# A change to a kernel

A Trainium2 kernel in raw Bass. Each change is traced through the code before it is run; then its result is given, and at the end why.

## The inputs

From the reference program:

~~~python
kernel_name = 'mk_gnn_resnorm_d1_gnn_r8_1a9384'
_drawn_inputs = setup_inputs
def setup_inputs(seed: int=0):
    np.random.seed(seed)
    _w = jnp.asarray
    def _rec_inputs():
        import jax
        import jax.numpy as jnp
        _gk = jax.random.key(seed)
        x = -0.0006008 + 1.001 * jax.random.normal(jax.random.fold_in(_gk, 1), (6250, 128), jnp.float32)
        _s = jax.random.randint(jax.random.fold_in(_gk, 2), (50000,), 0, 6250, jnp.int32)
        _d = jax.random.randint(jax.random.fold_in(_gk, 3), (50000,), 0, 6250, jnp.int32)
        _loop = jnp.arange(6250, dtype=jnp.int32)
        src = jnp.concatenate([_s, _d, _loop])
        dst = jnp.concatenate([_d, _s, _loop])
        _o = jnp.argsort(dst, stable=True)
        src = src[_o]
        dst = dst[_o]
        edge_attr_128 = 0.000167468 + 1.0002 * jax.random.normal(jax.random.fold_in(_gk, 11), (106250, 128), jnp.float32)
        return (x, src, dst, edge_attr_128)
    x, src, dst, edge_attr_128 = _rec_inputs()
    def _L0_gnn_setup():
        import jax, jax.numpy as jnp
        import numpy as np
        N_NODES = 2500
        N_EDGES = 40000
        D = 128
        LN_EPS = 1e-05
        key = jax.random.key(seed)
        k1, k2, k3, k4 = jax.random.split(key, 4)
        x = jax.random.normal(k1, (N_NODES, D), dtype=jnp.float32)
        edge_index = jax.random.randint(k2, (2, N_EDGES), 0, N_NODES, dtype=jnp.int64)
        edge_attr = jax.random.normal(k3, (N_EDGES, D), dtype=jnp.float32)
        W = jax.random.normal(k4, (3 * D, D), dtype=jnp.float32) / np.sqrt(3 * D)
        b = jnp.zeros((D,), dtype=jnp.float32)
        gamma = jnp.ones((D,), dtype=jnp.float32)
        beta = jnp.zeros((D,), dtype=jnp.float32)
        return {'x': x, 'edge_index': edge_index, 'edge_attr': edge_attr, 'W': W, 'b': b, 'gamma': gamma, 'beta': beta}
    _L0_gnn_all = _L0_gnn_setup()
    _L0_gnn_in = {k: v for k, v in _L0_gnn_all.items() if k in ('W', 'b', 'gamma', 'beta')}
    del _L0_gnn_all
    return {'x': x, 'src': src, 'dst': dst, 'edge_attr_128': edge_attr_128, 'L0_gnn_W': _L0_gnn_in['W'], 'L0_gnn_b': _L0_gnn_in['b'], 'L0_gnn_gamma': _L0_gnn_in['gamma'], 'L0_gnn_beta': _L0_gnn_in['beta']}
def setup_inputs(seed=0):
    import zlib
    import numpy as np
    out = dict(_drawn_inputs(seed))
    spreads = {'L0_gnn_b': (0.0, 0.1), 'L0_gnn_gamma': (1.0, 0.2), 'L0_gnn_beta': (0.0, 0.1)}
    factors = {}
    for name, (base, spread) in spreads.items():
        noise = np.random.default_rng([zlib.crc32(name.encode()), seed]).standard_normal(out[name].shape)
        drawn = base * np.exp(spread * noise) if base else spread * noise
        out[name] = jnp.asarray(drawn.astype(out[name].dtype))
    for name, factor in factors.items():
        out[name] = (out[name] * factor).astype(out[name].dtype)
    return out
~~~

## The kernel

This version passes the check below. Parts that the changes do not touch are left out, as marked.

~~~python
from contextlib import ExitStack
import concourse.bass as bass
from concourse import mybir
ALU = mybir.AluOpType
ACT = mybir.ActivationFunctionType
AX = mybir.AxisListType
F32 = mybir.dt.float32
BF16 = mybir.dt.bfloat16
I32 = mybir.dt.int32
P = 128
D = 128
TILES = 4
GROUP = TILES * P
RUN = GROUP // 2
ZW = D + 4
EPS = 1e-5
C_ID, C_ROW, C_TRI, C_IOTA, C_RUN, C_END = 0, P, 2 * P, 3 * P, 3 * P + 1, 3 * P + 5
def constants():
    import numpy as np
    c = np.zeros((P, C_END), np.float32)
    p = np.arange(P)
    c[:, C_ID:C_ID + P] = np.eye(P)
    c[:, C_ROW:C_ROW + P] = p[None, :] + 1
    c[:, C_TRI:C_TRI + P] = p[:, None] < p[None, :]
    c[:, C_IOTA] = p
    c[:, C_RUN:C_RUN + 4] = p[:, None] + P * np.arange(4)[None, :]
    return c
def gnn_kernel(nc, x, src, dst, edge, W, b, gamma, beta, consts, out):
    N, E = x.shape[0], edge.shape[0]
    BLOCKS = -(-N // P)
    LASTN = N - (BLOCKS - 1) * P
    PAIRS = -(-E // (2 * GROUP))
    NPAD = P * BLOCKS
    WIN_MAX = NPAD - P
    LASTE = E - (PAIRS - 1) * 2 * GROUP
    TAIL = LASTE - GROUP
    RUNS = (PAIRS * 2 * GROUP + BLOCKS * (RUN - 1)) // RUN
    RUNS += -RUNS % 16
    QUADS = PAIRS // 2
    OCTS = RUNS // 16
    CLEAR = RUNS
    ZROWS = (RUNS + 1 + BLOCKS) * RUN
    CH = 7
    CHUNKS = BLOCKS // CH
    assert 0 < TAIL <= GROUP and 2 < PAIRS <= P and BLOCKS == CH * CHUNKS and CHUNKS == 7 and RUNS <= 4 * P
    assert PAIRS % 2 == 0
    TN = 2 * TILES * PAIRS
    xb_rows = nc.dram_tensor("xb_rows", [NPAD, D], F32, kind="Internal").ap()
    sorted_rows = nc.dram_tensor("sorted_rows", [ZROWS, ZW], F32, kind="Internal").ap()
    with ExitStack() as ctx:
        def sb(name, shape, dt=F32):
            return ctx.enter_context(nc.sbuf_tensor(name, shape, dt))
        def ps(name, shape, dt=F32):
            return ctx.enter_context(nc.psum_tensor(name, shape, dt))
        def sem(name):
            return ctx.enter_context(nc.semaphore(name))
        con = sb("con", [P, C_END])
# ... lines 58 to 61 left out
        total = sb("total", [P, BLOCKS, D])
        xa = sb("xa", [P, BLOCKS, D])
        sched = sb("sched", [1, 2, 4 * P], I32)
        wmean = sb("wmean", [P, 4])
        bias2 = sb("bias2", [P, 2, D])
        ones = sb("ones", [P, P])
        ones_h = sb("ones_h", [P, P], BF16)
        tri_h = sb("tri_h", [P, P], BF16)
        ident_h = sb("ident_h", [P, P], BF16)
        early = xa[:].rearrange("p b d -> p (b d)")
        ids_i = early[:, 0:4 * GROUP].bitcast(I32).rearrange("p (n e) -> p n e", n=2)
        ids_f = early[:, 4 * GROUP:8 * GROUP].rearrange("p (n e) -> p n e", n=2)
        diag = early[:, 8 * GROUP:8 * GROUP + 6 * P].rearrange("p (n s k) -> p n s k", n=3, s=2)
        low_c = early[:, 8 * GROUP + 6 * P:8 * GROUP + 6 * P + TN].bitcast(I32).rearrange("p (q s k) -> p q s k", s=2, k=TILES)
        low_h = sb("low_h", [P, 2 * GROUP], BF16)
        high_h = sb("high_h", [P, 2 * GROUP], BF16)
        src_i = sb("src_i", [P, PAIRS, 2, TILES], I32)
        dst_i = sb("dst_i", [P, PAIRS, 2, TILES], I32)
        place = sb("place", [P, PAIRS, 2, TILES])
        block_h = sb("block_h", [P, TN], BF16)
        member = sb("member", [P, BLOCKS, TN], BF16)
        span = sb("span", [P, 4, 2])
        win_f = sb("win_f", [P, PAIRS, 2])
        win_i = sb("win_i", [P, 2 * PAIRS], I32)
        flags = sb("flags", [P, 2, 2 * PAIRS + 4], I32)
        count_f = sb("count_f", [P, BLOCKS])
        count_i = sb("count_i", [P, 2, BLOCKS], I32)
        runs = sb("runs", [P, BLOCKS])
        ends = sb("ends", [P, BLOCKS])
        past_end = sb("past_end", [P, 4, BLOCKS])
        run_cols = sb("run_cols", [P, 3, 4])
        fill_a = sb("fill_a", [P, BLOCKS])
        fill_b = sb("fill_b", [P, BLOCKS])
        fill_i = sb("fill_i", [P, BLOCKS], I32)
        clear = sb("clear", [P, 2 * ZW])
        work = sb("work", [P, 4 * CH * D])
        x_now = work[:, 0:2 * CH * D].rearrange("p (s j d) -> p s j d", s=2, d=D)
        xb_now = work[:, 2 * CH * D:4 * CH * D].rearrange("p (s j d) -> p s j d", s=2, d=D)
        xT = sb("xT", [P, 2, TILES, P])
        ea = work[:, 0 * GROUP:2 * GROUP].rearrange("p (s k d) -> p s k d", s=2, k=TILES)
        eaT = work[:, 2 * GROUP:4 * GROUP].rearrange("p (s k d) -> p s k d", s=2, k=TILES)
# ... lines 103 to 105 left out
        zrow = sb("zrow", [P, 4, TILES, ZW])
# ... lines 107 to 126 left out
        pD = ps("pD", [P, GROUP])
        pH = [ps(f"pH{s}", [P, TILES, D]) for s in range(2)]
        pM = ps("pM", [P, TILES, D])
        pS = ps("pS", [P, GROUP])
        pR = ps("pR", [P, GROUP])
        pX = ps("pX", [P, TILES, P])
# ... lines 133 to 137 left out
        ident = con[:, C_ID:C_ID + P]
# ... lines 139 to 143 left out
        total_in = sem("total_in")
        ids_in = sem("ids_in")
        pads_set = sem("pads_set")
        clear_set = sem("clear_set")
# ... lines 148 to 152 left out
        spans_spread = sem("spans_spread")
        windows_ready = sem("windows_ready")
        members_ready = sem("members_ready")
        counted = sem("counted")
        runs_found = sem("runs_found")
        runs_turned = sem("runs_turned")
        sched_ready = sem("sched_ready")
        filled = sem("filled")
        x_turned = sem("x_turned")
        xT_copied = sem("xT_copied")
        node_done = [sem(f"node_done{i}") for i in range(4)]
        node_kept = [sem(f"node_kept{i}") for i in range(4)]
        xb_out = [sem(f"xb_out{s}") for s in range(2)]
        ea_in = [sem(f"ea_in{s}") for s in range(2)]
        window_in = [sem(f"window_in{s}") for s in range(2)]
# ... lines 168 to 201 left out
        stored = [sem(f"stored{s}") for s in range(2)]
        def past(at, n):
            return not isinstance(at, int) or at >= n
        def run_quads(eng, step, load=None):
            def four(q):
                if load:
                    load(q)
                for s in range(4):
                    step(q, s)
            four(0)
            with eng.Fori(1, QUADS - 1) as q:
                four(q)
            four(QUADS - 1)
        def run_octs(eng, step, load=None):
            def eight(q):
                for s in range(8):
                    if load and s % 4 == 0:
                        load(2 * q + s // 4)
                    step(q, s)
            eight(0)
            with eng.Fori(1, OCTS - 1) as q:
                eight(q)
            eight(OCTS - 1)
        def shift(q, s, n, steps, width):
            at, slot = (s + n) // width, (s + n) % width
            if isinstance(q, int):
                return (q + at, slot) if 0 <= q + at < steps else None
            return (q if at == 0 else q + at), slot
        def registers(eng, name, n):
            regs = [eng.alloc_register(f"{name}{i}") for i in range(n)]
            def load(table, at, most):
                eng.load(regs, table[0:1, bass.ds(at, n)])
                return [eng.snap(reg, min_val=0, max_val=most) for reg in regs]
            return load
        def run_chunks(eng, step):
            step(0, 0)
            step(1, 1)
            with eng.Fori(1, CHUNKS // 2) as i:
                step(2 * i, 0)
                step(2 * i + 1, 1)
            step(CHUNKS - 1, 0)
        BATCHES = ((0, TILES), (TILES, CH))
        BANKS = ((0, 2), (2, 4), (4, 6), (6, 7))
        node_bank = (pS[:], pD[:], pM[:].rearrange("p k d -> p (k d)"), pT[:].rearrange("p k j -> p (k j)"))
        def column(table, q, s):
            return table[:, bass.ds(2 * q + s // 2, 1), s % 2, :].rearrange("p a k -> p (a k)")
        block = ctx.enter_context(nc.Block())
        @block.sync
        def _(sp):
            sp.dma_start(con[:], consts).then_inc(con_in, 16)
            sp.dma_start(w[:], W.rearrange("(c k) n -> k c n", k=P)).then_inc(small_in, 16)
            for row, to in ((b, bias2[:, 0, :]), (gamma, gamma_b[:]), (beta, beta_b[:])):
                sp.dma_start(to, row.rearrange("(a d) -> a d", a=1).to_broadcast([P, D])).then_inc(small_in, 16)
            sp.wait_ge(pads_set, 1)
            full = PAIRS - 1
            for n, ids in enumerate((src, dst)):
# ... lines 258 to 262 left out
            for c in range(CHUNKS):
                slot, b0 = c % 2, c * CH
                if c >= 2:
                    sp.wait_ge(x_turned, 2 * (c - 1))
                whole = min(CH, BLOCKS - 1 - b0)
                sp.dma_start(x_now[:, slot, 0:whole, :], x[b0 * P:(b0 + whole) * P, :].rearrange("(j p) d -> p j d", p=P)
                             ).then_inc(x_in[slot], 32 if whole == CH else 16)
                if whole < CH:
                    sp.dma_start(x_now[0:LASTN, slot, whole, :], x[(b0 + whole) * P:N, :]).then_inc(x_in[slot], 16)
            sp.wait_ge(pads_set, 2)
            sp.dma_start(total[:, 0:BLOCKS - 1, :], x[0:(BLOCKS - 1) * P, :].rearrange("(j p) d -> p j d", p=P)
                         ).then_inc(total_in, 16)
            sp.dma_start(total[0:LASTN, BLOCKS - 1, :], x[(BLOCKS - 1) * P:N, :]).then_inc(total_in, 16)
            sp.wait_ge(clear_set, 1)
            sp.dma_start(sorted_rows[CLEAR * RUN:(CLEAR + 1) * RUN, :].rearrange("(p k) d -> p (k d)", p=P), clear[:]
                         ).then_inc(filled, 16)
            sp.wait_ge(sched_ready, 1)
            with sp.Fori(0, BLOCKS) as i:
                at = sp.value_load(fill_i[0:1, bass.ds(i, 1)], min_val=0, max_val=ZROWS - RUN)
                sp.dma_start(sorted_rows[bass.ds(at, RUN), :].rearrange("(p k) d -> p (k d)", p=P), clear[:]
                             ).then_inc(filled, 16)
            sp.wait_ge(xb_out[0], 16 * (CHUNKS - CHUNKS // 2))
            sp.wait_ge(xb_out[1], 16 * (CHUNKS // 2))
            sp.wait_ge(windows_ready, 1)
            def load_edges(q, s):
                g, pair, h = 4 * q + s, 2 * q + s // 2, s % 2
                if past(g, 2):
                    sp.wait_ge(ea_turned, g - 1)
                if isinstance(q, int) and g == 2 * PAIRS - 1:
# ... lines 292 to 294 left out
                    if TAIL % TILES:
                        sp.dma_start(ea[pt:pt + 1, h, 0:TAIL % TILES, :],
                                     edge[at + pt * TILES:E, :].rearrange("(p k) d -> p k d", p=1)).then_inc(ea_in[h], 16)
                else:
                    sp.dma_start(ea[:, h, :, :], edge[bass.ds(g * GROUP, GROUP), :].rearrange("(p k) d -> p k d", k=TILES)
                                 ).then_inc(ea_in[h], 16)
                if past(g, 2):
                    sp.wait_ge(h_ready, g - 1)
                sp.dma_start(window[:, h, :], xb_rows[bass.ds(starts[s], P), :]).then_inc(window_in[h], 16)
            load_starts = registers(sp, "start", 4)
            starts = []
            def starts_of(q):
                starts[:] = load_starts(win_i, 4 * q, WIN_MAX)
            run_quads(sp, load_edges, starts_of)
            for s in range(4):
                sp.wait_ge(sorted_out[s], 16 * TILES * QUADS)
            load_firsts = registers(sp, "first", 8)
            firsts = []
            def firsts_of(n):
                firsts[:] = load_firsts(sched[:, 1, :], 8 * n, CLEAR * RUN)
            def load_sorted(q, s):
                g, r = 8 * q + s, s % 4
                if past(g, 4):
                    sp.wait_ge(h2_ready, g - 3)
                for u in range(2):
                    sp.dma_start(zrow[:, r, 2 * u:2 * u + 2, :].rearrange("p k d -> p (k d)"),
                                 sorted_rows[bass.ds(firsts[2 * r + u], RUN), :].rearrange("(p k) d -> p (k d)", p=P)
                                 ).then_inc(z_in[r], 16)
            run_octs(sp, load_sorted, firsts_of)
            for c in range(CHUNKS):
# ... lines 325 to 327 left out
                sp.dma_start(out[b0 * P:(b0 + whole) * P, :].rearrange("(j p) d -> p j d", p=P), result[:, slot, 0:whole, :]
                             ).then_inc(stored[slot], 32 if whole == CH else 16)
                if whole < CH:
                    sp.dma_start(out[(b0 + whole) * P:N, :], result[0:LASTN, slot, whole, :]).then_inc(stored[slot], 16)
            sp.wait_ge(stored[0], 32 * (CHUNKS - CHUNKS // 2))
            sp.wait_ge(stored[1], 32 * (CHUNKS // 2))
        @block.gpsimd
        def _(pool):
            pool.memset(ids_i[:, 0, :], NPAD - 1)
            pool.memset(ids_i[:, 1, :], N - 1).then_inc(pads_set, 1)
            pool.memset(total[:, BLOCKS - 1, :], 0.0).then_inc(pads_set, 1)
            pool.memset(clear[:], 0.0).then_inc(clear_set, 1)
            def store_xb(c, slot):
                for i in range(4):
                    pool.wait_ge(node_kept[i], c + 1)
                pool.dma_start(xb_rows[bass.ds(c * CH * P, CH * P), :].rearrange("(j p) d -> p j d", p=P),
                               xb_now[:, slot, :, :]).then_inc(xb_out[slot], 16)
            run_chunks(pool, store_xb)
            pool.wait_ge(xb_out[0], 16 * (CHUNKS - CHUNKS // 2))
            pool.wait_ge(xb_out[1], 16 * (CHUNKS // 2))
            pool.wait_ge(windows_ready, 1)
            pool.wait_ge(filled, 16 * (BLOCKS + 1))
            outside_count = pool.alloc_register("outside_count")
            pool.reg_mov(outside_count, 0)
            load_flags = registers(pool, "outside", 4)
            outside = []
            def flags_of(q):
                outside[:] = load_flags(flags[:, 1, :], 4 * q + 4, 1)
            def gather(q, s, flag):
                g, h = 4 * q + s, s % 2
# ... lines 358 to 370 left out
            def scatter(q, s):
                g = 4 * q + s
                pool.wait_ge(row_ready, g + 1)
                pool.wait_ge(rows_kept, g + 1)
                pool.sem_inc(pool_go, 1)
                for k in range(TILES):
                    pool.indirect_dma_start(sorted_rows, bass.IndirectOffsetOnAxis(ap=row_now[s][:, k:k + 1], axis=0),
                                            zrow[:, s, k, :], None).then_inc(sorted_out[s], 16)
            def first_step(q, s):
                nxt = shift(q, s, 1, QUADS, 4)
                if nxt:
                    gather(*nxt, outside[s])
                scatter(q, s)
            gather(0, 0, pool.value_load(flags[0:1, 0, 0:1], min_val=0, max_val=1))
            run_quads(pool, first_step, flags_of)
            def build_src(q, s):
                g, r = 8 * q + s, s % 4
                pool.wait_ge(z_in[r], 32 * (2 * q + s // 4 + 1))
                if past(g, 8):
                    pool.wait_ge(summed, g - 7)
                pool.sem_inc(pool_go, 1)
                for k in range(TILES):
                    ins = pool.tensor_scalar(hotT[:, s, k, :], row_1, zrow[:, r, k, D:D + 1], None, ALU.is_equal)
                ins.then_inc(hotT_built, 1)
            run_octs(pool, build_src)
        @block.vector
        def _(dve):
            count = [0]
            def link(ins):
                count[0] += 1
                ins.then_inc(dve_step, 1)
                dve.wait_ge(dve_step, count[0])
            dve.memset(zrow[:], 0.0)
            dve.memset(flags[:], 0)
            dve.memset(ones[:], 1.0)
            dve.memset(ones_h[:], 1.0)
            dve.memset(eps[:], EPS)
            link(dve.memset(bias2[:, 1, :], 0.0))
            dve.wait_ge(small_in, 64)
            for c in range(3):
                dve.tensor_reduce(wmean[:, c:c + 1], w[:, c, :], AX.X, ALU.add)
            link(dve.tensor_reduce(wmean[:, 3:4], bias2[:, 0, :], AX.X, ALU.add))
            link(dve.tensor_scalar(wmean[:], wmean[:], 1.0 / D, None, ALU.mult))
            for c in range(3):
                dve.tensor_scalar(w[:, c, :], w[:, c, :], wmean[:, c:c + 1], None, ALU.subtract)
            dve.tensor_scalar(bias2[:, 0, :], bias2[:, 0, :], wmean[:, 3:4], None, ALU.subtract)
            dve.wait_ge(con_in, 16)
            dve.tensor_copy(tri_h[:], con[:, C_TRI:C_TRI + P])
            dve.tensor_copy(ident_h[:], ident).then_inc(weights_ready, 1)
            dve.wait_ge(weights_ready, 1)
            dve.wait_ge(ids_in, 16 * 6)
# ... lines 422 to 436 left out
            dve.nop().then_inc(ids_split, 1)
            for n, to in enumerate((src_i, dst_i)):
                for s in range(2):
                    dve.wait_ge(cols_turned, 2 * n + s + 1)
                    dve.tensor_copy(to[:, :, s, :], pH[s][:, :, 0:PAIRS].rearrange("p k q -> p q k")).then_inc(cols_read, 1)
            dve.wait_ge(cols_read, 4)
            dve.wait_ge(spans_spread, 1)
            dve.tensor_scalar(win_f[:], pM[:, 0:2, 0:PAIRS].rearrange("p s q -> p q s"), iota, None, ALU.add)
            dve.tensor_copy(win_i[:].rearrange("p (q s) -> p q s", s=2), pM[:, 2:4, 0:PAIRS].rearrange("p s q -> p q s"))
            for n, skip in enumerate((0, 3)):
                ins = dve.tensor_copy(flags[:, n, skip:skip + 2 * PAIRS].rearrange("p (q s) -> p q s", s=2),
                                      pT[:, 0:2, 0:PAIRS].rearrange("p s q -> p q s"))
            link(ins)
            dve.nop().then_inc(windows_ready, 1)
            link(dve.tensor_scalar(low_c, src_i[:], P - 1, None, ALU.bitwise_and))
            dve.tensor_scalar(place[:], low_c, 1.0, None, ALU.add)
            link(dve.tensor_tensor(src_i[:], src_i[:], low_c, ALU.subtract))
            link(dve.tensor_scalar(block_h[:], src_i[:].rearrange("p q s k -> p (q s k)"), 1.0 / P, 1.0, ALU.mult, ALU.add))
            with dve.Fori(0, CHUNKS) as i:
                for j in range(CH):
                    dve.tensor_scalar(member[:, bass.ds(i * CH + j, 1), :].rearrange("p a t -> p (a t)"), block_h[:],
                                      con[:, bass.ds(i * CH + j + C_ROW, 1)], None, ALU.is_equal).then_inc(members_ready, 1)
            def keep(c, slot):
                if past(c, 2):
                    dve.wait_ge(xb_out[slot], 8 * (c - slot))
                for i, (a, z) in enumerate(BANKS):
                    dve.wait_ge(node_done[i], c + 1)
                    got = node_bank[i][:, 0:(z - a) * 2 * D].rearrange("p (j n d) -> p j n d", n=2, d=D)
                    dve.tensor_tensor(xa[:, bass.ds(c * CH + a, z - a), :], got[:, :, 0, :],
                                      bias2[:, 0:1, :].to_broadcast([P, z - a, D]), ALU.add)
                    dve.tensor_copy(xb_now[:, slot, a:z, :], got[:, :, 1, :]).then_inc(node_kept[i], 1)
            run_chunks(dve, keep)
            dve.wait_ge(counted, 1)
            link(dve.tensor_reduce(count_f[:], pS[:, 0:BLOCKS * 2 * TILES].rearrange("p (b t) -> p b t", b=BLOCKS),
                                   AX.X, ALU.add))
            link(dve.tensor_scalar(count_i[:, 0, :], count_f[:], float(RUN - 1), None, ALU.add))
            link(dve.tensor_scalar(count_i[:, 1, :], count_i[:, 0, :], RUN.bit_length() - 1, None, ALU.logical_shift_right))
            link(dve.tensor_copy(runs[:], count_i[:, 1, :]))
            link(dve.tensor_tensor_scan(ends[:], ones[:, 0:BLOCKS], runs[:], 0.0, ALU.mult, ALU.add))
            link(dve.tensor_tensor(fill_a[:], ends[:], runs[:], ALU.subtract))
            link(dve.tensor_scalar(free_row[:], fill_a[0:1, :], float(RUN), None, ALU.mult))
            link(dve.tensor_scalar(fill_a[:], ends[:], float(RUN), -float(RUN), ALU.mult, ALU.add))
            link(dve.tensor_scalar(fill_b[:], con[:, C_ROW:C_ROW + BLOCKS], float(RUN), float(CLEAR * RUN), ALU.mult, ALU.add))
            link(dve.tensor_tensor(fill_b[:], fill_b[:], fill_a[:], ALU.subtract))
            link(dve.scalar_tensor_tensor(fill_b[:], runs[:], 0.0, fill_b[:], ALU.is_equal, ALU.mult))
            link(dve.tensor_tensor(fill_i[:], fill_a[:], fill_b[:], ALU.add))
            for i in range(4):
                ins = dve.tensor_scalar(past_end[:, i, :], ends[:], con[:, C_RUN + i:C_RUN + i + 1], None, ALU.is_le)
            link(ins)
            link(dve.tensor_reduce(run_cols[:, 2, :], past_end[:], AX.X, ALU.add))
            link(dve.tensor_scalar(run_cols[:, 0, :], run_cols[:, 2, :], BLOCKS - 1.0, None, ALU.min))
            link(dve.tensor_scalar(run_cols[:, 2, :], run_cols[:, 2, :], float(BLOCKS), None, ALU.is_ge))
            number = con[:, C_RUN:C_RUN + 4]
            link(dve.tensor_scalar(run_cols[:, 1, :], number, -float(RUN), float(CLEAR * RUN), ALU.mult, ALU.add))
            link(dve.tensor_tensor(run_cols[:, 1, :], run_cols[:, 1, :], run_cols[:, 2, :], ALU.mult))
            dve.scalar_tensor_tensor(run_cols[:, 1, :], number, float(RUN), run_cols[:, 1, :], ALU.mult, ALU.add
                                     ).then_inc(runs_found, 1)
            dve.wait_ge(runs_turned, 1)
            dve.tensor_copy(sched[:, 0, :], pD[0:1, :])
            dve.tensor_copy(sched[:, 1, :], pS[0:1, :]).then_inc(sched_ready, 1)
            dve.wait_ge(sched_ready, 1)
            def place_rows(q, s):
                g = 4 * q + s
                dve.wait_ge(free_found, g + 1)
                dve.tensor_copy(free_row[:], next_rows[0:1, TILES, :]).then_inc(free_kept, 1)
                if past(g, 1):
                    dve.wait_ge(row_found, g)
                dve.tensor_tensor(chosen[:], next_rows[:, 0:TILES, :],
                                  member[:, :, bass.ds(g * TILES, TILES)].rearrange("p b k -> p k b"),
                                  ALU.mult).then_inc(chosen_ready, 1)
                dve.wait_ge(chosen_ready, g + 1)
                if past(g, 1):
                    dve.wait_ge(row_ready, g)
                dve.tensor_reduce(row_f[:], chosen[:], AX.X, ALU.add).then_inc(row_found, 1)
                dve.wait_ge(row_found, g + 1)
                if past(q, 1):
                    dve.wait_ge(sorted_out[s], 16 * TILES * q)
                dve.tensor_copy(row_now[s][:], row_f[:]).then_inc(row_ready, 1)
            def build(q, s):
                g, pair, h = 4 * q + s, 2 * q + s // 2, s % 2
                dve.wait_ge(dst_spread, g + 1)
                if past(g, 2):
                    dve.wait_ge(h_ready, g - 1)
                dve.tensor_scalar(hot[:, h, :, :], pD[:].rearrange("p (j k) -> p k j", k=TILES),
                                  win_f[:, bass.ds(pair, 1), h], None, ALU.is_equal).then_inc(hot_built, 1)
            def ids(q, s):
                g = 4 * q + s
                if past(g, 2):
                    dve.wait_ge(settled, g - 1)
                dve.tensor_copy(dst_now[s % 2][:], column(dst_i, q, s)).then_inc(gather_ready, 1)
            load_flags = registers(dve, "apart", 4)
            outside = []
            def flags_of(q):
                outside[:] = load_flags(flags[:, 0, :], 4 * q, 1)
            def keep_rows(q, s):
                g, h = 4 * q + s, s % 2
                if past(q, 1):
                    dve.wait_ge(sorted_out[s], 16 * TILES * q)
                dve.tensor_copy(zrow[:, s, :, D:D + 1].rearrange("p k a -> p (k a)"), column(place, q, s))
                with dve.If(outside[s]):
                    dve.wait_ge(h_ready, g + 1)
                    dve.wait_ge(settled, g + 1)
                    dve.tensor_tensor(zrow[:, s, :, 0:D], pH[h][:], gat[:, h, :, :], ALU.add).then_inc(rows_kept, 1)
                with dve.Else():
                    dve.wait_ge(h_ready, g + 1)
                    dve.tensor_copy(zrow[:, s, :, 0:D], pH[h][:]).then_inc(rows_kept, 1)
            def first_step(q, s):
                nxt = shift(q, s, 1, QUADS, 4)
                if nxt:
                    build(*nxt)
                    ids(*nxt)
                keep_rows(q, s)
                if nxt:
                    place_rows(*nxt)
            for slot in range(2):
                dve.wait_ge(xb_out[slot], 16 * ((CHUNKS + 1 - slot) // 2))
            ids(0, 0)
            build(0, 0)
            place_rows(0, 0)
            run_quads(dve, first_step, flags_of)
            def join(q, s):
                g, r = 8 * q + s, s % 4
                dve.wait_ge(z_in[r], 32 * (2 * q + s // 4 + 1))
                dve.wait_ge(xa_picked, g + 1)
                dve.tensor_tensor(h_bank[r], h_bank[r], zrow[:, r, :, 0:D], ALU.add).then_inc(h2_ready, 1)
            def scale(q, s):
                g, r = 8 * q + s, s % 4
                dve.wait_ge(std_ready, g + 1)
                dve.reciprocal(rstd[:, r, :], std[:, r, :]).then_inc(rstd_ready, 1)
                dve.wait_ge(rstd_ready, g + 1)
                for k in range(TILES):
                    ins = dve.scalar_tensor_tensor(h_bank[r][:, k, :], h_bank[r][:, k, :], rstd[:, r, k:k + 1], gamma_b[:],
                                                   ALU.mult, ALU.mult)
                ins.then_inc(scaled, 1)
                dve.wait_ge(scaled, g + 1)
                dve.tensor_tensor(h_bank[r], h_bank[r], beta_b[:].unsqueeze(1).to_broadcast([P, TILES, D]), ALU.add
                                  ).then_inc(shifted, 1)
            def add_sums(q, s, at):
                g = 8 * q + s
                dve.wait_ge(summed, g + 1)
                for u in range(2):
                    rows = total[:, bass.ds(at[u], 1), :].rearrange("p a d -> p (a d)")
                    if past(g, 1) or u:
                        dve.wait_ge(added, 2 * g + u)
                    dve.tensor_tensor(rows, sum_bank[s % 2][:, u, :], rows, ALU.add).then_inc(added, 1)
            load_blocks = registers(dve, "into", 8)
            into = []
            def blocks_of(n):
                if past(n, 1):
                    into[:] = load_blocks(sched[:, 0, :], 8 * n - 8, BLOCKS - 1)
            def second_step(q, s):
                if shift(q, s, -4, OCTS, 8):
                    add_sums(*shift(q, s, -4, OCTS, 8), into[2 * (s % 4):2 * (s % 4) + 2])
                join(q, s)
                if shift(q, s, -1, OCTS, 8):
                    scale(*shift(q, s, -1, OCTS, 8))
            dve.wait_ge(total_in, 32)
            run_octs(dve, second_step, blocks_of)
            scale(OCTS - 1, 7)
# ... lines 596 to 610 left out
                                         ).then_inc(fin_scale, 1)
        @block.scalar
        def _(act):
            def xT_copy(c, slot):
                for i, (a, z) in enumerate(BATCHES):
                    act.wait_ge(x_turned, 2 * c + i + 1)
                    if past(c, 1):
                        for m in range(4):
                            act.wait_ge(node_done[m], c)
                    act.copy(xT[:, i, 0:z - a, :], pH[i][:, 0:z - a, :]).then_inc(xT_copied, 1)
            run_chunks(act, xT_copy)
            def eaT_copy(q, s):
                g = 4 * q + s
                act.wait_ge(ea_turned, g + 1)
                if past(g, 2):
                    act.wait_ge(h_ready, g - 1)
                act.copy(eaT[:, s % 2, :, :], pT[:]).then_inc(eaT_copied, 1)
            run_quads(act, eaT_copy)
            def hot_copy(q, s):
                g, r = 8 * q + s, s % 4
                act.wait_ge(hotT_turned, g + 1)
                if past(g, 4):
                    act.wait_ge(xa_picked, g - 3)
                act.copy(hot2[:, r, :, :], turn_bank[s % 2]).then_inc(hot2_copied, 1)
            def deviation(q, s):
                g, r = 8 * q + s, s % 4
                act.wait_ge(h2_ready, g + 1)
                for k in range(TILES):
                    ins = act.activation(squared[:, s % 2, k, :], h_bank[r][:, k, :], ACT.Square,
                                         accum_out=squares[:, r, k:k + 1])
                ins.then_inc(squares_done, 1)
                act.wait_ge(squares_done, g + 1)
                act.activation(std[:, r, :], squares[:, r, :], ACT.Sqrt, bias=eps[:], scale=1.0 / D).then_inc(std_ready, 1)
            def relu(q, s):
                g, r = 8 * q + s, s % 4
                act.wait_ge(shifted, g + 1)
                if past(g, 4):
                    act.wait_ge(summed, g - 3)
                act.activation(msg[:, r, :, :], h_bank[r], ACT.Relu).then_inc(msg_ready, 1)
            def second_step(q, s):
                if shift(q, s, 1, OCTS, 8):
                    hot_copy(*shift(q, s, 1, OCTS, 8))
                deviation(q, s)
                if shift(q, s, -1, OCTS, 8):
                    relu(*shift(q, s, -1, OCTS, 8))
            hot_copy(0, 0)
            run_octs(act, second_step)
            relu(OCTS - 1, 7)
            for c in range(CHUNKS):
                slot, js = c % 2, slice(c * CH, (c + 1) * CH)
                act.wait_ge(fin_var, c + 1)
                act.activation(sdev[:, js], moments[:, js, 1], ACT.Sqrt, bias=eps[:], scale=1.0).then_inc(fin_std, 1)
                act.wait_ge(fin_scale, c + 1)
                if c >= 2:
                    act.wait_ge(stored[slot], 32 * (c // 2))
                for j in range(c * CH, (c + 1) * CH):
                    ins = act.activation(result[:, slot, j - c * CH, :], total[:, j, :], ACT.Identity,
                                         bias=offset[:, j:j + 1], scale=rdev[:, j:j + 1])
                ins.then_inc(fin_done, 1)
        @block.tensor
        def _(pe):
# ... lines 672 to 688 left out
            def node_step(c, slot):
                pe.wait_ge(x_in[slot], 16 * (c - slot) + 32)
                for i, (a, z) in enumerate(BATCHES):
                    if past(c, 1):
                        pe.wait_ge(xT_copied, 2 * c - 1 + i)
                    for j in range(a, z):
                        ins = pe.transpose(pH[i][:, j - a, :], x_now[:, slot, j, :], ident)
                    ins.then_inc(x_turned, 1)
                for m, (a, z) in enumerate(BANKS):
                    pe.wait_ge(xT_copied, 2 * c + (1 if z <= TILES else 2))
                    if past(c, 1):
                        pe.wait_ge(node_kept[m], c)
                    for j in range(a, z):
                        i = 0 if j < TILES else 1
                        ins = pe.matmul(node_bank[m][:, (j - a) * 2 * D:(j - a + 1) * 2 * D], xT[:, i, j - BATCHES[i][0], :],
                                        w[:, 0:2, :].rearrange("p n d -> p (n d)"), start=True, stop=True)
                    ins.then_inc(node_done[m], 1)
            run_chunks(pe, node_step)
            pe.wait_ge(members_ready, BLOCKS)
            pe.wait_ge(node_kept[0], CHUNKS)
            every = pS[:, 0:BLOCKS * 2 * TILES].rearrange("p (b t) -> p b t", b=BLOCKS)
            def tally(q, start, stop):
                return pe.matmul(every, ones_h[:], member[:, :, bass.ds(q * 2 * TILES, 2 * TILES)], start=start, stop=stop)
            tally(0, True, False)
            with pe.Fori(1, PAIRS - 1) as q:
                tally(q, False, False)
            tally(PAIRS - 1, False, True).then_inc(counted, 1)
            pe.wait_ge(runs_found, 1)
            for n, to in enumerate((pD, pS)):
                pe.wait_ge(node_kept[n], CHUNKS)
                for i in range(4):
                    ins = pe.matmul(to[0:1, i * P:(i + 1) * P], run_cols[:, n, i:i + 1], ident, start=True, stop=True)
            ins.then_inc(runs_turned, 1)
            pe.wait_ge(sched_ready, 1)
            for m in range(4):
                pe.wait_ge(node_kept[m], CHUNKS)
            def front(q, s):
                g, pair, h = 4 * q + s, 2 * q + s // 2, s % 2
                tail = isinstance(q, int) and g == 2 * PAIRS - 1 and TAIL % TILES
                if past(g, 1):
                    pe.wait_ge(hot_built, g)
                pick = ident_h[0:PAIRS, bass.ds(pair, 1)].to_broadcast([PAIRS, P])
# ... lines 731 to 752 left out
            def products(q, s):
                g, pair, h = 4 * q + s, 2 * q + s // 2, s % 2
                pe.wait_ge(eaT_copied, g + 1)
                pe.wait_ge(hot_built, g + 1)
                pe.wait_ge(window_in[h], 16 * (pair + 1))
                if past(g, 2):
                    pe.wait_ge(rows_kept, g - 1)
                for k in range(TILES):
                    pe.matmul(pH[h][:, k, :], eaT[:, h, k, :], w[:, 2, :], start=True, stop=False)
                    ins = pe.matmul(pH[h][:, k, :], hot[:, h, k, :], window[:, h, :], start=False, stop=True)
                ins.then_inc(h_ready, 1)
            def first_step(q, s):
                nxt = shift(q, s, 1, QUADS, 4)
                products(q, s)
                if nxt:
                    front(*nxt)
                    free_rows(*nxt)
# ... lines 770 to 772 left out
            def turn_hot(q, s):
                g = 8 * q + s
                pe.wait_ge(hotT_built, g + 1)
                if past(g, 2):
                    pe.wait_ge(hot2_copied, g - 1)
                for k in range(TILES):
                    ins = pe.transpose(turn_bank[s % 2][:, k, :], hotT[:, s, k, :], ident)
                ins.then_inc(hotT_turned, 1)
            def pick_xa(q, s, at):
                g, r = 8 * q + s, s % 4
                pe.wait_ge(hot2_copied, g + 1)
                if past(g, 4):
                    pe.wait_ge(msg_ready, g - 3)
                for u in range(2):
                    for k in (2 * u, 2 * u + 1):
                        ins = pe.matmul(h_bank[r][:, k, :], hot2[:, r, k, :],
                                        xa[:, bass.ds(at[u], 1), :].rearrange("p a d -> p (a d)"), start=True, stop=True)
                ins.then_inc(xa_picked, 1)
            def sum_up(q, s):
                g, r = 8 * q + s, s % 4
                pe.wait_ge(msg_ready, g + 1)
                if past(g, 2):
                    pe.wait_ge(added, 2 * g - 2)
                for u in range(2):
                    for k in (2 * u, 2 * u + 1):
                        ins = pe.matmul(sum_bank[s % 2][:, u, :], hotT[:, s, k, :], msg[:, r, k, :], start=(k == 2 * u),
                                        stop=(k == 2 * u + 1))
                ins.then_inc(summed, 1)
            load_blocks = registers(pe, "of", 8)
            of = []
            def blocks_of(n):
                of[:] = load_blocks(sched[:, 0, :], 8 * n, BLOCKS - 1)
            def second_step(q, s):
                pick_xa(q, s, of[2 * (s % 4):2 * (s % 4) + 2])
                if shift(q, s, 1, OCTS, 8):
                    turn_hot(*shift(q, s, 1, OCTS, 8))
                if shift(q, s, -2, OCTS, 8):
                    sum_up(*shift(q, s, -2, OCTS, 8))
# ... lines 811 to 815 left out
def kernel(x, src, dst, edge_attr_128, L0_gnn_W, L0_gnn_b, L0_gnn_gamma, L0_gnn_beta):
# ... lines 817 to 824 left out
    for name, a in named.items():
        a = _np.ascontiguousarray(a)
        arrays[f"in_{name}"] = a
        args.append(nc.dram_tensor(f"in_{name}", a.shape, _mybir.dt.from_np(a.dtype), kind="ExternalInput").ap())
    args.append(nc.dram_tensor("out_0", x.shape, _mybir.dt.float32, kind="ExternalOutput").ap())
# ... lines 830 to 833 left out
~~~

## The check

Each version is built for the chip and then run in the instruction-level simulator with its race detector on. The run must end, and the outputs must be finite and agree with the reference within bounds. A version can fail by a data race, a semaphore race, a deadlock, NaN or inf, wrong values, a read of memory that it has not written, or a refusal by the build. The simulator fills memory that was never written with NaN and refuses most reads of bytes that still belong to an earlier tile.

## Change 1, to the kernel above

~~~diff
--- before.py
+++ after.py
@@ -68,7 +68,7 @@
         ones_h = sb("ones_h", [P, P], BF16)
         tri_h = sb("tri_h", [P, P], BF16)
         ident_h = sb("ident_h", [P, P], BF16)
-        early = xa[:].rearrange("p b d -> p (b d)")
+        early = total[:].rearrange("p b d -> p (b d)")
         ids_i = early[:, 0:4 * GROUP].bitcast(I32).rearrange("p (n e) -> p n e", n=2)
         ids_f = early[:, 4 * GROUP:8 * GROUP].rearrange("p (n e) -> p n e", n=2)
         diag = early[:, 8 * GROUP:8 * GROUP + 6 * P].rearrange("p (n s k) -> p n s k", n=3, s=2)
@@ -84,7 +84,7 @@
         win_f = sb("win_f", [P, PAIRS, 2])
         win_i = sb("win_i", [P, 2 * PAIRS], I32)
         flags = sb("flags", [P, 2, 2 * PAIRS + 4], I32)
-        count_f = sb("count_f", [P, BLOCKS])
+        count_p = sb("count_p", [P, BLOCKS])
         count_i = sb("count_i", [P, 2, BLOCKS], I32)
         runs = sb("runs", [P, BLOCKS])
         ends = sb("ends", [P, BLOCKS])
@@ -92,7 +92,7 @@
         run_cols = sb("run_cols", [P, 3, 4])
         fill_a = sb("fill_a", [P, BLOCKS])
         fill_b = sb("fill_b", [P, BLOCKS])
-        fill_i = sb("fill_i", [P, BLOCKS], I32)
+        fill_i = sb("fill_i", [P, BLOCKS + -BLOCKS % 8], I32)
         clear = sb("clear", [P, 2 * ZW])
         work = sb("work", [P, 4 * CH * D])
         x_now = work[:, 0:2 * CH * D].rearrange("p (s j d) -> p s j d", s=2, d=D)
@@ -156,6 +156,7 @@
         counted = sem("counted")
         runs_found = sem("runs_found")
         runs_turned = sem("runs_turned")
+        fills_ready = sem("fills_ready")
         sched_ready = sem("sched_ready")
         filled = sem("filled")
         x_turned = sem("x_turned")
@@ -245,6 +246,14 @@
         node_bank = (pS[:], pD[:], pM[:].rearrange("p k d -> p (k d)"), pT[:].rearrange("p k j -> p (k j)"))
         def column(table, q, s):
             return table[:, bass.ds(2 * q + s // 2, 1), s % 2, :].rearrange("p a k -> p (a k)")
+        def clear_runs(eng, name, first, count):
+            load_fills = registers(eng, name, 4)
+            with eng.Fori(0, count // 4) as i:
+                for at in load_fills(fill_i, i * 4 + first, ZROWS - RUN):
+                    eng.dma_start(sorted_rows[bass.ds(at, RUN), :].rearrange("(p k) d -> p (k d)", p=P), clear[:]
+                                  ).then_inc(filled, 16)
+        FILLS = BLOCKS + -BLOCKS % 8
+        FILLS_SP = FILLS // 2
         block = ctx.enter_context(nc.Block())
         @block.sync
         def _(sp):
@@ -269,18 +278,11 @@
                              ).then_inc(x_in[slot], 32 if whole == CH else 16)
                 if whole < CH:
                     sp.dma_start(x_now[0:LASTN, slot, whole, :], x[(b0 + whole) * P:N, :]).then_inc(x_in[slot], 16)
-            sp.wait_ge(pads_set, 2)
-            sp.dma_start(total[:, 0:BLOCKS - 1, :], x[0:(BLOCKS - 1) * P, :].rearrange("(j p) d -> p j d", p=P)
-                         ).then_inc(total_in, 16)
-            sp.dma_start(total[0:LASTN, BLOCKS - 1, :], x[(BLOCKS - 1) * P:N, :]).then_inc(total_in, 16)
             sp.wait_ge(clear_set, 1)
             sp.dma_start(sorted_rows[CLEAR * RUN:(CLEAR + 1) * RUN, :].rearrange("(p k) d -> p (k d)", p=P), clear[:]
                          ).then_inc(filled, 16)
-            sp.wait_ge(sched_ready, 1)
-            with sp.Fori(0, BLOCKS) as i:
-                at = sp.value_load(fill_i[0:1, bass.ds(i, 1)], min_val=0, max_val=ZROWS - RUN)
-                sp.dma_start(sorted_rows[bass.ds(at, RUN), :].rearrange("(p k) d -> p (k d)", p=P), clear[:]
-                             ).then_inc(filled, 16)
+            sp.wait_ge(fills_ready, 1)
+            clear_runs(sp, "sp_fill", 0, FILLS_SP)
             sp.wait_ge(xb_out[0], 16 * (CHUNKS - CHUNKS // 2))
             sp.wait_ge(xb_out[1], 16 * (CHUNKS // 2))
             sp.wait_ge(windows_ready, 1)
@@ -306,6 +308,10 @@
             def starts_of(q):
                 starts[:] = load_starts(win_i, 4 * q, WIN_MAX)
             run_quads(sp, load_edges, starts_of)
+            sp.wait_ge(pads_set, 2)
+            sp.dma_start(total[:, 0:BLOCKS - 1, :], x[0:(BLOCKS - 1) * P, :].rearrange("(j p) d -> p j d", p=P)
+                         ).then_inc(total_in, 16)
+            sp.dma_start(total[0:LASTN, BLOCKS - 1, :], x[(BLOCKS - 1) * P:N, :]).then_inc(total_in, 16)
             for s in range(4):
                 sp.wait_ge(sorted_out[s], 16 * TILES * QUADS)
             load_firsts = registers(sp, "first", 8)
@@ -335,18 +341,21 @@
         def _(pool):
             pool.memset(ids_i[:, 0, :], NPAD - 1)
             pool.memset(ids_i[:, 1, :], N - 1).then_inc(pads_set, 1)
-            pool.memset(total[:, BLOCKS - 1, :], 0.0).then_inc(pads_set, 1)
             pool.memset(clear[:], 0.0).then_inc(clear_set, 1)
+            pool.memset(flags[:], 0)
+            pool.memset(zrow[:], 0.0).then_inc(clear_set, 1)
             def store_xb(c, slot):
                 for i in range(4):
                     pool.wait_ge(node_kept[i], c + 1)
                 pool.dma_start(xb_rows[bass.ds(c * CH * P, CH * P), :].rearrange("(j p) d -> p j d", p=P),
                                xb_now[:, slot, :, :]).then_inc(xb_out[slot], 16)
             run_chunks(pool, store_xb)
+            pool.wait_ge(members_ready, 1)
+            pool.memset(total[:, BLOCKS - 1, :], 0.0).then_inc(pads_set, 1)
             pool.wait_ge(xb_out[0], 16 * (CHUNKS - CHUNKS // 2))
             pool.wait_ge(xb_out[1], 16 * (CHUNKS // 2))
             pool.wait_ge(windows_ready, 1)
-            pool.wait_ge(filled, 16 * (BLOCKS + 1))
+            pool.wait_ge(filled, 16 * (FILLS + 1))
             outside_count = pool.alloc_register("outside_count")
             pool.reg_mov(outside_count, 0)
             load_flags = registers(pool, "outside", 4)
@@ -400,12 +409,11 @@
                 count[0] += 1
                 ins.then_inc(dve_step, 1)
                 dve.wait_ge(dve_step, count[0])
-            dve.memset(zrow[:], 0.0)
-            dve.memset(flags[:], 0)
             dve.memset(ones[:], 1.0)
             dve.memset(ones_h[:], 1.0)
             dve.memset(eps[:], EPS)
             link(dve.memset(bias2[:, 1, :], 0.0))
+            link(dve.memset(fill_i[:], (ZROWS - RUN)))
             dve.wait_ge(small_in, 64)
             for c in range(3):
                 dve.tensor_reduce(wmean[:, c:c + 1], w[:, c, :], AX.X, ALU.add)
@@ -443,6 +451,7 @@
             dve.wait_ge(spans_spread, 1)
             dve.tensor_scalar(win_f[:], pM[:, 0:2, 0:PAIRS].rearrange("p s q -> p q s"), iota, None, ALU.add)
             dve.tensor_copy(win_i[:].rearrange("p (q s) -> p q s", s=2), pM[:, 2:4, 0:PAIRS].rearrange("p s q -> p q s"))
+            dve.wait_ge(clear_set, 2)
             for n, skip in enumerate((0, 3)):
                 ins = dve.tensor_copy(flags[:, n, skip:skip + 2 * PAIRS].rearrange("p (q s) -> p q s", s=2),
                                       pT[:, 0:2, 0:PAIRS].rearrange("p s q -> p q s"))
@@ -455,21 +464,10 @@
             with dve.Fori(0, CHUNKS) as i:
                 for j in range(CH):
                     dve.tensor_scalar(member[:, bass.ds(i * CH + j, 1), :].rearrange("p a t -> p (a t)"), block_h[:],
-                                      con[:, bass.ds(i * CH + j + C_ROW, 1)], None, ALU.is_equal).then_inc(members_ready, 1)
-            def keep(c, slot):
-                if past(c, 2):
-                    dve.wait_ge(xb_out[slot], 8 * (c - slot))
-                for i, (a, z) in enumerate(BANKS):
-                    dve.wait_ge(node_done[i], c + 1)
-                    got = node_bank[i][:, 0:(z - a) * 2 * D].rearrange("p (j n d) -> p j n d", n=2, d=D)
-                    dve.tensor_tensor(xa[:, bass.ds(c * CH + a, z - a), :], got[:, :, 0, :],
-                                      bias2[:, 0:1, :].to_broadcast([P, z - a, D]), ALU.add)
-                    dve.tensor_copy(xb_now[:, slot, a:z, :], got[:, :, 1, :]).then_inc(node_kept[i], 1)
-            run_chunks(dve, keep)
+                                      con[:, bass.ds(i * CH + j + C_ROW, 1)], None, ALU.is_equal, ALU.add,
+                                      accum_out=count_p[:, bass.ds(i * CH + j, 1)]).then_inc(members_ready, 1)
             dve.wait_ge(counted, 1)
-            link(dve.tensor_reduce(count_f[:], pS[:, 0:BLOCKS * 2 * TILES].rearrange("p (b t) -> p b t", b=BLOCKS),
-                                   AX.X, ALU.add))
-            link(dve.tensor_scalar(count_i[:, 0, :], count_f[:], float(RUN - 1), None, ALU.add))
+            link(dve.tensor_scalar(count_i[:, 0, :], pR[:, 0:BLOCKS], float(RUN - 1), None, ALU.add))
             link(dve.tensor_scalar(count_i[:, 1, :], count_i[:, 0, :], RUN.bit_length() - 1, None, ALU.logical_shift_right))
             link(dve.tensor_copy(runs[:], count_i[:, 1, :]))
             link(dve.tensor_tensor_scan(ends[:], ones[:, 0:BLOCKS], runs[:], 0.0, ALU.mult, ALU.add))
@@ -479,7 +477,7 @@
             link(dve.tensor_scalar(fill_b[:], con[:, C_ROW:C_ROW + BLOCKS], float(RUN), float(CLEAR * RUN), ALU.mult, ALU.add))
             link(dve.tensor_tensor(fill_b[:], fill_b[:], fill_a[:], ALU.subtract))
             link(dve.scalar_tensor_tensor(fill_b[:], runs[:], 0.0, fill_b[:], ALU.is_equal, ALU.mult))
-            link(dve.tensor_tensor(fill_i[:], fill_a[:], fill_b[:], ALU.add))
+            dve.tensor_tensor(fill_i[:, 0:BLOCKS], fill_a[:], fill_b[:], ALU.add).then_inc(fills_ready, 1)
             for i in range(4):
                 ins = dve.tensor_scalar(past_end[:, i, :], ends[:], con[:, C_RUN + i:C_RUN + i + 1], None, ALU.is_le)
             link(ins)
@@ -492,8 +490,8 @@
             dve.scalar_tensor_tensor(run_cols[:, 1, :], number, float(RUN), run_cols[:, 1, :], ALU.mult, ALU.add
                                      ).then_inc(runs_found, 1)
             dve.wait_ge(runs_turned, 1)
-            dve.tensor_copy(sched[:, 0, :], pD[0:1, :])
-            dve.tensor_copy(sched[:, 1, :], pS[0:1, :]).then_inc(sched_ready, 1)
+            dve.tensor_copy(sched[:, 0, :], pX[0:1, :, :].rearrange("a k j -> a (k j)"))
+            dve.tensor_copy(sched[:, 1, :], pR[0:1, :]).then_inc(sched_ready, 1)
             dve.wait_ge(sched_ready, 1)
             def place_rows(q, s):
                 g = 4 * q + s
@@ -614,11 +612,21 @@
             def xT_copy(c, slot):
                 for i, (a, z) in enumerate(BATCHES):
                     act.wait_ge(x_turned, 2 * c + i + 1)
-                    if past(c, 1):
-                        for m in range(4):
-                            act.wait_ge(node_done[m], c)
                     act.copy(xT[:, i, 0:z - a, :], pH[i][:, 0:z - a, :]).then_inc(xT_copied, 1)
-            run_chunks(act, xT_copy)
+            def keep(c, slot):
+                if past(c, 2):
+                    act.wait_ge(xb_out[slot], 8 * (c - slot))
+                for i, (a, z) in enumerate(BANKS):
+                    act.wait_ge(node_done[i], c + 1)
+                    got = node_bank[i][:, 0:(z - a) * 2 * D].rearrange("p (j n d) -> p j n d", n=2, d=D)
+                    act.copy(xa[:, bass.ds(c * CH + a, z - a), :], got[:, :, 0, :])
+                    act.copy(xb_now[:, slot, a:z, :], got[:, :, 1, :]).then_inc(node_kept[i], 1)
+            def node_step(c, slot):
+                xT_copy(c, slot)
+                keep(c, slot)
+            run_chunks(act, node_step)
+            act.wait_ge(fills_ready, 1)
+            clear_runs(act, "act_fill", FILLS_SP, FILLS - FILLS_SP)
             def eaT_copy(q, s):
                 g = 4 * q + s
                 act.wait_ge(ea_turned, g + 1)
@@ -700,24 +708,19 @@
                         pe.wait_ge(node_kept[m], c)
                     for j in range(a, z):
                         i = 0 if j < TILES else 1
-                        ins = pe.matmul(node_bank[m][:, (j - a) * 2 * D:(j - a + 1) * 2 * D], xT[:, i, j - BATCHES[i][0], :],
-                                        w[:, 0:2, :].rearrange("p n d -> p (n d)"), start=True, stop=True)
+                        to = node_bank[m][:, (j - a) * 2 * D:(j - a + 1) * 2 * D]
+                        pe.matmul(to, xT[:, i, j - BATCHES[i][0], :], w[:, 0:2, :].rearrange("p n d -> p (n d)"),
+                                  start=True, stop=False)
+                        ins = pe.matmul(to, ones[0:1, :], bias2[0:1, :, :].rearrange("p n d -> p (n d)"),
+                                        start=False, stop=True)
                     ins.then_inc(node_done[m], 1)
             run_chunks(pe, node_step)
             pe.wait_ge(members_ready, BLOCKS)
-            pe.wait_ge(node_kept[0], CHUNKS)
-            every = pS[:, 0:BLOCKS * 2 * TILES].rearrange("p (b t) -> p b t", b=BLOCKS)
-            def tally(q, start, stop):
-                return pe.matmul(every, ones_h[:], member[:, :, bass.ds(q * 2 * TILES, 2 * TILES)], start=start, stop=stop)
-            tally(0, True, False)
-            with pe.Fori(1, PAIRS - 1) as q:
-                tally(q, False, False)
-            tally(PAIRS - 1, False, True).then_inc(counted, 1)
+            pe.matmul(pR[:, 0:BLOCKS], ones[:], count_p[:], start=True, stop=True).then_inc(counted, 1)
             pe.wait_ge(runs_found, 1)
-            for n, to in enumerate((pD, pS)):
-                pe.wait_ge(node_kept[n], CHUNKS)
+            for n, to in enumerate((pX[0:1, :, :].rearrange("a k j -> a (k j)"), pR[0:1, :])):
                 for i in range(4):
-                    ins = pe.matmul(to[0:1, i * P:(i + 1) * P], run_cols[:, n, i:i + 1], ident, start=True, stop=True)
+                    ins = pe.matmul(to[:, i * P:(i + 1) * P], run_cols[:, n, i:i + 1], ident, start=True, stop=True)
             ins.then_inc(runs_turned, 1)
             pe.wait_ge(sched_ready, 1)
             for m in range(4):
~~~

### Trace

1. Hunks in order.
- `early` becomes a view of `total`, not `xa`.
- `count_f` becomes `count_p`; `fill_i` grows from 49 to 56 columns; semaphore `fills_ready` is added.
- `clear_runs` runs on sp and act, four registers per trip.
- sp: the `total` loads move after `run_quads`, and the wait on `sched_ready` goes.
- gpsimd: takes the memsets of `flags` and `zrow` (`clear_set` 2); the `total` memset moves behind `members_ready`; the `filled` target becomes `16 * (FILLS + 1)`.
- vector: presets `fill_i`; `member` gains `accum_out`; `keep` leaves; counts come from `pR`; `sched` is read from `pX` and `pR`.
- scalar: gains `keep` and half of the clears, and drops waits on `node_done`.
- tensor: adds a bias matmul, replaces the tally by one matmul into `pR`, and turns runs into `pX` and `pR`.

2. Constants: BLOCKS = 49, PAIRS = 104, RUNS = (106496 + 49*255)//256 = 464, already a multiple of 16. CLEAR = 464, ZROWS = 514*256. FILLS = 49 + 7 = 56, FILLS_SP = 28, so each engine makes 7 trips of 4. `fill_i` grows by 28 bytes per partition.

3. Does `early` in `total` collide with new writers? It uses 4096 + 768 + 832 = 5696 columns of 6272. The pool memset of block 48 starts at column 6144, above that. The sp loads into blocks 0..47 come after `pads_set` 2, which follows `members_ready` 1. That increment sits on a vector instruction after the last `low_c` readers and behind linked ones. Vector also waited `cols_read`, `spans_spread` and `ids_in` before that. Part of the early code is left out, but these waits bound its printed consumers. Vector reads `total` only after `total_in` reaches 32.

4. `zrow` and `flags`: pool writes `clear` (1), `flags`, then `zrow` (2). Vector has `dve.wait_ge(clear_set, 2)` before its flags copies and hence before `keep_rows`. Pool's own flag loads follow `windows_ready`. Both increments come from one engine in program order, so sp's wait for 1 means `clear` is done. Closed.

5. Can scalar overwrite `xT` while PE reads it, now that the `node_done` waits are gone? Scalar runs `xT_copy(0)`, `keep(0)`, `xT_copy(1)`. `keep(0)` waits `node_done[i] >= 1` for all four banks, so every matmul of chunk 0 has ended. Chunk 3 is preceded by `keep(2)`, with `node_done >= 3`; chunk 6 by `keep(5)`, with 6. The dropped wait is supplied by queue order.

6. Does the new scalar order deadlock? PE for chunk 1 waits `xT_copied >= 1` and `>= 2` before transposing, both from `xT_copy(0)`, then `node_kept[m] >= 1` from `keep(0)`. `keep(0)` needs only `node_done` 1, from chunk 0. For c = 2, `xb_out[0] >= 16` comes from pool's first store; for c = 6, 48 comes from the third store on that slot. Chunk 6 ends the chain. After it, scalar waits `fills_ready`, which needs `counted`, reached by PE after its last chunk. No cycle.

7. Bias matmul: `ones[0:1, :]` against `bias2[0:1, :, :]` adds bias to the 128 xa columns and 0 to the xb columns. The Trainium skill's PSUM page says `first_mm` clears bits over the whole bank. Each group is closed before the next starts; block j+1's start clears block j's bits but not its finished data. `ones` and `bias2` are written before `weights_ready` on the same vector queue. PE's wait on it falls in left-out lines, but `w` needs the same wait.

8. Counts: `count_p` holds per-partition sums over 832 columns for each of 49 blocks; ones transposed times `count_p` gives the totals on every partition. `accum_out` is fp32, and the values are exact integers. PE waits `members_ready >= 49`. Vector reads `pR` after `counted`, then PE rewrites `pR[0:1, :]` only after `runs_found`, a later vector instruction. `pX` is read after `runs_turned`, and PE waits `sched_ready` before `front`. Seven declared banks plus `pT` make eight, so neither shares a bank with `keep`'s reads.

9. sp's later read of `sched`: vector writes it, then posts `row_ready`; pool scatters; sp waits all `sorted_out`. The order is transitive, so removing sp's `sched_ready` wait exposes nothing.

10. `filled`: 1 + 28 + 28 = 57 DMAs, and pool waits 16*57. Only the full total is awaited, so mixing two queues is harmless there.

11. Which DRAM rows do the clears write? Columns 0..48 hold `fill_a + fill_b`. For a nonempty block this is its last run, one per block and distinct. For an empty block, `fill_b` gives CLEAR*RUN + (b+1)*RUN, a different spare run for each. Self-loops make every block nonempty here. The largest spare is run 513, for block 48.

12. Columns 49..55 come from `dve.memset(fill_i[:], (ZROWS - RUN))` and stay 513*256, since the later write covers only `fill_i[:, 0:BLOCKS]`. Scalar's trips start at 28, 32, ..., 48, 52. Trip 5 loads columns 48..51, of which 49, 50 and 51 are equal; trip 6 loads 52..55, all equal. sp's share 0..27 has no duplicates.

13. So does anything order those seven DMAs? The loop body is `eng.dma_start(sorted_rows[bass.ds(at, RUN), :]...).then_inc(filled, 16)` with no `wait_ge` between trips. Every one writes rows 131328..131583 of `sorted_rows`. The Trainium skill's DMA page says that two DMAs on one queue are not ordered in their writes and that the completion semaphore is the ordering. The sole wait on `filled` is pool's, after all 57. These are overlapping write/write pairs with no intervening completion. The data is zero in each and the rows are never gathered, so values cannot go wrong; the violation is the unordered access itself.

14. Remaining places: `fill_i`'s preset is linked before its later partial write; `fills_ready` is posted by that write, so both engines load finished values. The memset value 131328 is exact in fp32. Scalar may issue DMA. No other new overlap in DRAM appears.

15. Weighing: values, bank use and waits hold at every traced place. The one fault met is the set of seven unordered clears of run 513 on the scalar queue, present on every schedule. The doubt is whether the detector treats same-queue DMAs as ordered. The forecast is a data race in DRAM at scalar's trips 5 and 6.

Verdict before the run: it fails with a data race (chance of passing: 37 in 100).

### Result

The version failed with a data race.

~~~text
RaceCondition: Single-core race (core 0)
WRITE(sorted_rows) without proper synchronization with prior op WRITE(sorted_rows) that updates filled to 704, but this WRITE only waited on filled >= 0. Both are SDMA packets (numbered per (queue, engine) ring, over the whole run, in the order their producers registered them): prior is packets on HWDGE queue of Activation (qActDynamicHW) engines 0,1,2,3,4,5,6,7,8,9,10,11,12,13,14,15 (#21 on engine 0); current is packets on HWDGE queue of Activation (qActDynamicHW) engines 0,1,2,3,4,5,6,7,8,9,10,11,12,13,14,15 (#22 on engine 0): same ring (engine 0), but no packet from #21 up to (not including [cut]
Prior Instruction I-3482 : ACT DMACopy out=[dt.float32@sorted_rows_set:R[Activation_tmp_3480][[264, 128], [1, 264]], R64[Activation_bcreg1_lo:Activation_bcreg1_hi]] in=[dt.float32@clear_set:[[264, 128], [1, 264]], R64[Activation_bcreg1_lo:Activation_bcreg1_hi]] queue=qActDynamicHW mode=Copy oob_is_err=True cce_op=AluOpType.bypass single_packet=False ant_dge_precooked=True  update:S[filled]+=16
Current Instruction I-3487 : ACT DMACopy out=[dt.float32@sorted_rows_set:R[Activation_tmp_3485][[264, 128], [1, 264]], R64[Activation_bcreg1_lo:Activation_bcreg1_hi]] in=[dt.float32@clear_set:[[264, 128], [1, 264]], R64[Activation_bcreg1_lo:Activation_bcreg1_hi]] queue=qActDynamicHW mode=Copy oob_is_err=True cce_op=AluOpType.bypass single_packet=False ant_dge_precooked=True  update:S[filled]+=16
~~~

## Trying a fix

Steps 12 and 13 found it: I-3482 and I-3487 are scalar clears on `qActDynamicHW`, at 704 and `filled >= 0`; the message is cut. The padding must go: exactly BLOCKS clears, each with its own run, a remainder outside the loop. Waits on the shared `filled` would be harder to count.

~~~diff
--- before.py
+++ after.py
@@ -93,5 +93,5 @@
         fill_a = sb("fill_a", [P, BLOCKS])
         fill_b = sb("fill_b", [P, BLOCKS])
-        fill_i = sb("fill_i", [P, BLOCKS + -BLOCKS % 8], I32)
+        fill_i = sb("fill_i", [P, BLOCKS], I32)
         clear = sb("clear", [P, 2 * ZW])
         work = sb("work", [P, 4 * CH * D])
@@ -253,6 +253,10 @@
                     eng.dma_start(sorted_rows[bass.ds(at, RUN), :].rearrange("(p k) d -> p (k d)", p=P), clear[:]
                                   ).then_inc(filled, 16)
-        FILLS = BLOCKS + -BLOCKS % 8
-        FILLS_SP = FILLS // 2
+            for i in range(first + count - count % 4, first + count):
+                at = eng.value_load(fill_i[0:1, i:i + 1], min_val=0, max_val=ZROWS - RUN)
+                eng.dma_start(sorted_rows[bass.ds(at, RUN), :].rearrange("(p k) d -> p (k d)", p=P), clear[:]
+                              ).then_inc(filled, 16)
+        FILLS = BLOCKS
+        FILLS_SP = FILLS // 8 * 4
         block = ctx.enter_context(nc.Block())
         @block.sync
@@ -414,5 +418,4 @@
             dve.memset(eps[:], EPS)
             link(dve.memset(bias2[:, 1, :], 0.0))
-            link(dve.memset(fill_i[:], (ZROWS - RUN)))
             dve.wait_ge(small_in, 64)
             for c in range(3):
~~~

Sync clears columns 0..23 in six trips; scalar clears 24..47 in six trips and column 48 alone. The 49 runs are distinct, and with the CLEAR run they make 50 DMAs, which matches `16 * (FILLS + 1)`. `fill_i` is wholly written before `fills_ready`, so its preset is not needed. The one extra register load is a small risk; a later fault that the early stop hid is the larger one. Chance of passing: 77 in 100.

The patched version passed the check.

The patched version passes, so 50 clears of distinct runs satisfy the detector. It cures the fault and adds no wait. The two-queue split stays; only the even padding is given up. "The padding must go" is too strong: pad entries aimed at seven further runs in a larger `sorted_rows` would, by the code, also be disjoint. Nothing printed shows a second place to mend. The patched version was not run on a chip, and no hunk is proven alone.

## Why change 1 failed

The deciding rule, in the error message and on the DMA page of the Trainium skill alike, is that sharing a ring does not order two writes; a completion wait does. Before the change, `sp.Fori(0, BLOCKS)` had no wait between trips either. Its 49 distinct runs protected it.

On a chip (not run) all seven would write zeros from `clear`, and pool waits for all 57 completions, so by the code only the checker objects.

The trace in hindsight. Steps 12 and 13 decided it, and both hold. The result settles the doubt in step 15: the detector does not take two writes on one HWDGE ring as ordered. Steps 3, 7 and 8 rested partly on left-out lines, namely the early readers of `early`, PE's wait before its first products, and the declaration of `pT`. The patched version keeps the changes that those steps examined and passes, though its run does not test them one by one.

To carry over. When a table of DMA destinations is padded so that a loop divides evenly, check whether the pad entries share one destination and whether a completion wait separates the writes. A shared queue is not such a wait, even where the data is identical.
